# A change to a kernel

A Trainium2 kernel in raw Bass. Each change is traced through the code before it is run; then its result is given, and at the end why.

## The inputs

From the reference program:

~~~python
kernel_name = 'mk_gps_d1_gnn_r8_0c1124'
~~~

The reference program's inputs, by name, type and shape:

~~~text
x: float32 [2500, 512]
src: int32 [80000]
dst: int32 [80000]
L0_gnn_W_e: float32 [8, 512, 64]
L0_gnn_W_r: float32 [8, 512, 64]
L0_gnn_a: float32 [8, 320]
L0_mix_W_in: float32 [512, 512]
L0_mix_b_in: float32 [512]
L0_mix_Wq: float32 [64, 32]
L0_mix_Wk: float32 [64, 32]
L0_mix_Wv: float32 [64, 64]
L0_mix_W_out: float32 [512, 512]
L0_mix_b_out: float32 [512]
L0_ffn_gate_w: float32 [8, 512]
L0_ffn_w1: float32 [8, 256, 512]
L0_ffn_w2: float32 [8, 512, 256]
L0_ffn_w3: float32 [8, 256, 512]
L0_ffn_sw1: float32 [256, 512]
L0_ffn_sw2: float32 [512, 256]
~~~

## The kernel

This version passes the check below. Parts that the changes do not touch are left out, as marked.

~~~python
import concourse.bass as bass
from concourse import mybir
from contextlib import ExitStack
F32 = mybir.dt.float32
BF16 = mybir.dt.bfloat16
I32 = mybir.dt.int32
ALU = mybir.AluOpType
ACT = mybir.ActivationFunctionType
AX = mybir.AxisListType
N, E, F, HEADS, D = 2500, 80000, 512, 8, 64
SLICE, EXPERTS, INNER = 32, 8, 256
P = 128
L = 125
NB = N // L
KF = F // P
GROUP = 2
GE = GROUP * P
CHUNKS = P // HEADS
STRIP = P // KF
MAX_GROUPS = (E + NB * (GE - 1)) // GE
PIECE_GROUPS = -(-MAX_GROUPS // CHUNKS)
GROUPS = PIECE_GROUPS * CHUNKS
ST = GROUPS * GROUP
EP = ST * P
PIECE = EP // CHUNKS
PT = PIECE // P
ROW_BITS = P.bit_length() - 1
ROW_SETS = -(-E // (P * P))
SORT_BITS = ROW_BITS * 2 + (ROW_SETS - 1).bit_length()
LANE_AFTER = [m % 2 for m in range(SORT_BITS - ROW_BITS)]
EDGE_COLS = E // P
V_SETS = 3
V_ROWS = GROUPS // V_SETS
# ... lines 34 to 40 stand in the diff
R = D // KF
PARTS = 3
PART_LOADS = 4
EW = F + HEADS
RECS = 4
RESIDUAL_STORES = 5
BIG = 1e38
# ... lines 48 to 50 left out
    def link(ins):
        count[0] += 1
        ins.then_inc(sem, 1)
        eng.wait_ge(sem, base + count[0])
    link.count = count
# ... lines 56 to 75 left out
def in_turns(eng, turns, steps, bufs):
    last = max(behind for behind, _ in steps)
# ... lines 78 to 99 left out
def clear_semaphores(nc, sems):
    with nc.Block() as block:
        @block.gpsimd
        def _(pool):
# ... lines 104 to 110 stand in the diff
            return ctx.enter_context(nc.sbuf_tensor(name, shape, dt))
        def ps(name, shape):
            return ctx.enter_context(nc.psum_tensor(name, shape, F32))
        sems = []
# ... lines 115 to 118 left out
        def of_space(size, dt=F32):
            taken[0] += size
            part = space[:, taken[0] - size:taken[0]]
# ... lines 122 to 129 left out
        src_i, dst_i = early[:, 0:EDGE_COLS].bitcast(I32), early[:, EDGE_COLS:2 * EDGE_COLS].bitcast(I32)
# ... lines 131 to 136 left out
        spread = early[0:V_ROWS, 0:2 * GROUPS].rearrange("p (i c v) -> p i c v", i=2, c=V_SETS)
        merged_i = early[0:V_ROWS, 0:V_SETS * GE].bitcast(I32).rearrange("p (c x) -> p c x", c=V_SETS)
        key_i, source_i = (early[:, V_SETS * GE + h * ST:V_SETS * GE + (h + 1) * ST].bitcast(I32) for h in range(2))
        source = early[:, V_SETS * GE + 2 * ST:V_SETS * GE + 3 * ST]
        ids_begin = V_SETS * GE + 3 * ST
        local_b = early[0:V_ROWS, ids_begin:ids_begin + V_SETS * GE // 2].bitcast(BF16).rearrange("p (c x) -> p c x", c=V_SETS)
        row_of = of_space(ST).rearrange("p (v j) -> p v j", j=GROUP)
        row_parts = [of_space(PARTS * EW // 2)[0:L, :].bitcast(BF16).rearrange("p (s c) -> p s c", s=PARTS) for h in range(2)]
        late = sb("sort_rows", [P, KF * F])
# ... lines 146 to 152 stand in the diff
        qt_all, kt_all = sb("qt_all", [P, 2, N]), sb("kt_all", [P, 2, N])
        flat_q, flat_k = (one[:, :, :].rearrange("p g n -> p (g n)") for one in (qt_all, kt_all))
        w_in_t = flat_q[:, 0:KF * F].rearrange("p (c f) -> p c f", c=KF)
        w_in = flat_k[:, 0:KF * F].rearrange("p (k f) -> p k f", k=KF)
# ... lines 157 to 172 left out
        head_row_i, head_row = sb("head_row_i", [P, 1], I32), sb("head_row", [P, 1])
# ... lines 174 to 177 left out
        parity_i, parity = sb("parity_i", [P, 1], I32), sb("parity", [P, 1])
# ... lines 179 to 184 left out
        v_iota, row_iota = sb("v_iota", [P, V_SETS]), sb("row_iota", [P, ROW_SETS])
        passed, moved = sb("passed", [P, V_SETS, NB - 1]), sb("moved", [P, V_SETS, NB - 1])
        block_of, group_of, beyond = sb("block_of", [P, V_SETS]), sb("group_of", [P, V_SETS]), sb("beyond", [P, V_SETS])
        ends = sb("list_ends", [1, 2], I32)
# ... lines 189 to 191 left out
        iotas_ready, consts_ready, ends_set, edges_in, zeroed = (sem(n) for n in ("iotas_ready", "consts_ready", "ends_set", "edges_in", "zeroed"))
        w_in_in, mix_in, w_r_in, w_e_in, a_in, w_out_in = (sem(n) for n in ("w_in_in", "mix_in", "w_r_in", "w_e_in", "a_in", "w_out_in"))
# ... lines 194 to 200 left out
        pick_set, keys_picked, map_done, merged_out = (sem(n) for n in ("pick_set", "keys_picked", "map_done", "merged_out"))
# ... lines 202 to 211 left out
        block = block_ctx.enter_context(nc.Block())
# ... lines 213 to 222 left out
        @block.sync
        def _(sp):
            sp.dma_start(src_i, a["src"].rearrange("(p t) -> p t", t=EDGE_COLS)).then_inc(edges_in, 16)
            sp.dma_start(dst_i, a["dst"].rearrange("(p t) -> p t", t=EDGE_COLS)).then_inc(edges_in, 16)
            x_rows = a["x"].rearrange("(t p) f -> p t f", p=L)
            for i in range(X_PARTS):
# ... lines 229 to 236 stand in the diff
                sp.wait_ge(u_set, t + 1)
                sp.dma_start(tab_v[cols(t), :], row_v[t % 2][0:L, :]).then_inc(rows_out[t % 2], 16)
# ... lines 239 to 245 stand in the diff
                sp.wait_ge(rows_out[h], 48 * (NB // 2))
            sp.wait_ge(qk_done, NB)
            sp.wait_ge(merged_out, 64)
            per = NB // PART_LOADS
            for i in range(PART_LOADS):
                sp.dma_start(parts[:, i * per:(i + 1) * per, :, :].rearrange("p b s c -> p b (s c)"),
                             tab_parts[i * per * L:(i + 1) * per * L, :].rearrange("(b p) c -> p b c", p=L)).then_inc(parts_in, 16)
            sp.wait_ge(parts_in, 16 * PART_LOADS)
        @block.gpsimd
        def _(pool):
            g_ = nc.gpsimd
            g_.memset(wqk2[:, :], 0.0)
            g_.memset(wv2[:, :], 0.0).then_inc(zeroed, 1)
            g_.iota(row[:, :], pattern=[[1, P]], base=0, channel_multiplier=0, allow_small_or_imprecise_dtypes=True).then_inc(iotas_ready, 1)
            g_.iota(col[:, :], pattern=[[1, 1]], base=0, channel_multiplier=1, allow_small_or_imprecise_dtypes=True).then_inc(iotas_ready, 1)
            g_.memset(ones[:, :], 1.0).then_inc(consts_ready, 1)
            g_.memset(eps[:, :], 1e-5)
            g_.iota(parity_i[:, :], pattern=[[1, 1]], base=0, channel_multiplier=1).then_inc(iotas_ready, 1)
            g_.iota(row_iota[:, :], pattern=[[P, ROW_SETS]], base=0, channel_multiplier=1, allow_small_or_imprecise_dtypes=True).then_inc(iotas_ready, 1)
            g_.iota(v_iota[:, :], pattern=[[V_ROWS, V_SETS]], base=0, channel_multiplier=1, allow_small_or_imprecise_dtypes=True).then_inc(iotas_ready, 1)
# ... lines 266 to 272 stand in the diff
            g_.tensor_scalar(half_prd, a_row[:, :, 4, :], 0.5, None, ALU.mult).then_inc(square_link, 1)
            pool.wait_ge(fold_kept, 2)
            pool.wait_ge(w_e_in, 16 * KF)
            g_.tensor_tensor(product[0], w_e, a_part(0), ALU.mult).then_inc(product_set, 1)
            g_.tensor_tensor(product[1], w_e, a_part(1), ALU.mult).then_inc(product_set, 1)
            pool.wait_ge(w_r_in, 16 * KF)
            pool.wait_ge(term_set, 1)
            g_.tensor_tensor(product[0], w_r, a_part(2), ALU.mult).then_inc(product_set, 1)
# ... lines 281 to 283 left out
            def square(t):
# ... lines 285 to 288 left out
                g_.tensor_tensor(in_place_order(squares[0:L, t % 2, :]), h_r, h_r, ALU.mult).then_inc(square_link, 1)
                pool.wait_ge(square_link, t + 2)
                flat = squares[0:L, t % 2, :].rearrange("p (h d) -> p h d", h=HEADS)
                g_.tensor_tensor(flat, flat, half_prd[0:L, :, :], ALU.mult).then_inc(squares_set, 1)
            def subtract(t, part):
                if part == 0:
# ... lines 295 to 297 left out
                    g_.tensor_tensor(rest[0:L, t % 2, :], row_v[t % 2][0:L, 0:F], row_parts[t % 2][:, 0, 0:F], ALU.subtract).then_inc(rest1_set, 1)
                else:
                    pool.wait_ge(part1_set, t + 1)
                    g_.tensor_tensor(rest[0:L, t % 2, :], rest[0:L, t % 2, :], row_parts[t % 2][:, 1, 0:F], ALU.subtract).then_inc(rest2_set, 1)
            for t in range(NB):
                square(t)
                subtract(t, 0)
                if t >= 1:
                    subtract(t - 1, 1)
            subtract(NB - 1, 1)
        @block.vector
        def _(dve):
# ... lines 310 to 317 left out
            rows = [late[:, h * WIDE:(h + 1) * WIDE] for h in range(2)]
            v.memset(rows[0][:, EDGE_COLS:WIDE], float(PAD_RECORD))
# ... lines 320 to 324 left out
            v.tensor_scalar(limit[:, :], row[:, 1:NB + 1], float(L * KEY), None, ALU.mult)
            v.tensor_scalar(first_head[:, :], row[0:1, :], float(SLICE), None, ALU.is_lt)
            v.tensor_scalar(head_row_i[:, :], head_row_i[:, :], D.bit_length() - 1, None, ALU.logical_shift_right)
# ... lines 328 to 333 left out
            v.tensor_tensor(of_even[:, :], ones[:, :], of_odd[:, :], ALU.subtract)
            dve.wait_ge(edges_in, 32)
            link(v.scalar_tensor_tensor(rows[0][:, 0:EDGE_COLS], src_i, float(KEY), dst_i, ALU.mult, ALU.add))
# ... lines 337 to 392 left out
            def table():
# ... lines 394 to 396 left out
                link(v.tensor_tensor(count[:, :], head_count[:, :], tail_count[:, 0:NB], ALU.subtract))
# ... lines 398 to 437 left out
            def normalize(t, done):
                v.tensor_scalar(xn[t % 2][:, :], x_sb[:, t, :], moments[:, t, 0:1], rstd[:, t:t + 1], ALU.subtract, ALU.mult).then_inc(done, 1)
            def shift_q(t):
# ... lines 441 to 444 left out
                v.tensor_tensor(q_exp[:, :, :], q, q_max[:, :].unsqueeze(2).broadcast_to([L, HEADS, SLICE]), ALU.subtract).then_inc(q_shifted, 1)
# ... lines 446 to 532 left out
            for t in range(NB):
                dve.wait_ge(mix_done, t + 1)
                v.tensor_tensor(x_sb[:, t, :], (ps_xt, ps_qk, ps_sq)[t % 3][0:L, :], x_sb[:, t, :], ALU.add).then_inc(mix_added, 1)
        @block.tensor
        def _(pe):
# ... lines 538 to 562 left out
            def turn_lanes(m):
                at, sets = m % 2 * ROW_BITS % 2, sets_of(m)
# ... lines 565 to 595 left out
            def spread_table():
                pe.wait_ge(spread_set, 1)
                t_.matmul(ps_mirror[:, 0:GROUPS], ones[0:V_ROWS, :], spread[:, 0, :, :].rearrange("p c v -> p (c v)"), start=True, stop=True)
                t_.matmul(ps_plain[:, 512:512 + GROUPS], ones[0:V_ROWS, :], spread[:, 1, :, :].rearrange("p c v -> p (c v)"), start=True, stop=True).then_inc(spread_done, 1)
# ... lines 600 to 727 left out
        def _(act):
# ... lines 729 to 755 left out
            def reverse_rows(m):
                sets, at = sets_of(m), m % 2 * ROW_BITS % 2
                first = ROW_SETS - 1 if last_merge(m) else 0
                act.wait_ge(rows_sorted, m + 1)
                sc.copy(backward[:, first:sets, :], by_row[at][:, first:sets, ::-1]).then_inc(rows_reversed, 1)
# ... lines 761 to 856 left out
            act.wait_ge(kvw_done, 1)
            act.wait_ge(rows_out[0], 48 * (NB // 2))
            act.wait_ge(rows_out[1], 48 * (NB // 2))
            sc.copy(kvw[:, 0, :], ps_hr[:, :])
# ... lines 861 to 867 stand in the diff
    TURNS = GROUPS // TURN
    assert TURNS * TURN == GROUPS and GROUP == 2 and ID_GROUPS * ID_SETS == TURN
    HALF = EW // 2
    with ExitStack() as ctx:
        def sb(name, shape, dt=F32):
            return ctx.enter_context(nc.sbuf_tensor(name, shape, dt))
        def ps(name, shape, dt=F32):
            return ctx.enter_context(nc.psum_tensor(name, shape, dt))
        def sem(name):
            return ctx.enter_context(nc.semaphore(name))
# ... lines 878 to 880 left out
        ids = [sb(f"edge_ids{s}", [L, ID_GROUPS * GE], BF16) for s in range(ID_SETS)]
        onehot_t = sbs("source_onehot_t", [L, GROUP, P], BF16)
        w, w_abs = rows, sbs("w_abs", [P, KF, GE])
        z = sbs("z", [P, KF, GE])
        score = sbs("score", [P, GE])
        a_abs, prd, minus_prd = sb("a_abs", [P, KF]), sb("prd", [P, KF]), sb("minus_prd", [P, KF])
        tiny, corner = sb("tiny", [P, KF]), sb("corner", [P, KF])
        head_i, head_f = sb("head_i", [P, 1], I32), sb("head_f", [P, 1])
        head_sum, head_weight = sb("head_sum", [P, STRIP]), sb("head_weight", [P, KF, STRIP])
        ps_w = ps("ps_w", [P, KF, GE])
# ... lines 891 to 901 left out
        block = ctx.enter_context(nc.Block())
        @block.sync
        def _(sp):
            for tile, part in ((a_abs, 3), (prd, 4)):
                for h in range(HEADS):
                    sp.dma_start(tile[h * R:(h + 1) * R, :], a["L0_gnn_a"][h, part * D:(part + 1) * D].rearrange("(c r) -> r c", r=R),
# ... lines 908 to 917 stand in the diff
                    sp.wait_ge(score_kept, t * BUFS + (h + 1))
                    for c in range(KF):
                        sp.dma_start(scores[c * HEADS:(c + 1) * HEADS, DS((BUFS * t + h) * GE, GE)],
                                     score[h][c * STRIP:c * STRIP + HEADS, :]).then_inc(score_out[h], 16)
                for h in range(BUFS):
                    sp.wait_ge(score_out[h], t * (16 * KF) + 16 * KF)
                    sp.sem_inc(score_free, 1)
        @block.gpsimd
        def _(pool):
            nc.gpsimd.iota(head_i[:, :], pattern=[[1, 1]], base=0, channel_multiplier=1).then_inc(iota_set, 1)
            for n in range(GROUPS):
                q = n % RING
                if n >= RING:
                    pool.wait_ge(summed, n - RING + 1)
                for j in range(GROUP):
                    tile = n * GROUP + j
                    nc.gpsimd.indirect_dma_start(rows[q][:, j, :], None, tab_v,
                                                 bass.IndirectOffsetOnAxis(ap=edge["dst"][:, tile:tile + 1], axis=0)).then_inc(gathered[q], 16)
        @block.vector
        def _(dve):
# ... lines 938 to 940 left out
            link(v.tensor_scalar(head_i[:, :], head_i[:, :], R.bit_length() - 1, None, ALU.logical_shift_right))
# ... lines 942 to 956 left out
            def locate(n, q, turn):
                at_least(dve, ids_in[q // ID_GROUPS], turn * 16 + 16)
                at_least(dve, expanded, (n - BUFS + 1) * GROUP)
                x = q % ID_GROUPS * GE
                v.tensor_scalar(onehot_t[q % BUFS][:, :, :].rearrange("p j e -> p (j e)"), ids[q // ID_GROUPS][:, x:x + GE], col[0:L, 0:1], None, ALU.is_equal).then_inc(located, 1)
            def differ(n, q, turn, j):
# ... lines 963 to 965 left out
                v.tensor_tensor(w[q % RING][:, j, :].rearrange("p (a b) -> p a b", a=2), rows[q % RING][:, j, :].rearrange("p (a b) -> p a b", a=2),
                                ps_u[j][:, :, 0:HALF], ALU.subtract).then_inc(differed, 1)
# ... lines 968 to 971 left out
            def multiply(n, q, turn):
# ... lines 973 to 975 left out
                for c in range(KF):
                    ins = v.scalar_tensor_tensor(z[h][:, c, :], w_abs[h][:, c, :], corner[:, c:c + 1], w_abs[h][:, c, :], ALU.subtract, ALU.mult)
                ins.then_inc(z_set, 1)
            in_turns(v, TURNS, ((2, differ_first), (2, differ_second), (4, multiply), (0, locate)), TURN)
        @block.tensor
        def _(pe):
            pe.wait_ge(vectors_set, 1)
            pe.wait_ge(parts_in, 16 * PART_LOADS)
            block_of = {}
            def expand(n, q, j, b):
                at_least(pe, located, n + 1)
                at_least(pe, differed, n * GROUP + j - 1)
                for half in range(2):
                    for part in range(PARTS):
                        rows_of_part = parts[:, DS(b, 1), part, half * HALF:(half + 1) * HALF].rearrange("p o c -> p (o c)")
                        ins = nc.tensor.matmul(ps_u[j][:, half, 0:HALF], onehot_t[q % BUFS][:, j, :], rows_of_part, start=part == 0, stop=part == PARTS - 1)
                ins.then_inc(expanded, 1)
            def expand_first(n, q, turn):
                block_of[q] = pe.value_load(group_block[0:1, DS(n, 1)], min_val=0, max_val=NB - 1)
# ... lines 995 to 1004 left out
            def add_heads(n, q, turn):
# ... lines 1006 to 1008 left out
                for c in range(KF):
                    strip = ps_heads[q % 2][c * STRIP:(c + 1) * STRIP, 0:GE]
# ... lines 1011 to 1016 left out
        @block.scalar
        def _(act):
            sc = nc.scalar
            def fetch_ids(n, q, turn):
                if q % ID_GROUPS == 0:
                    at_least(act, located, n - TURN + ID_GROUPS)
                    act.dma_start(ids[q // ID_GROUPS][:, :], local_ids[DS(n, ID_GROUPS), :].rearrange("g x -> (g x)").partition_broadcast(L)).then_inc(ids_in[q // ID_GROUPS], 16)
            def magnitudes(n, q, turn):
                h = q % BUFS
                at_least(act, turned, n + 1)
                at_least(act, z_set, n - BUFS + 1)
                sc.activation(w_abs[h][:, :, :], ps_w[:, :, :], ACT.Abs).then_inc(abs_set, 1)
            def keep_scores(n, q, turn):
                at_least(act, summed, n + 1)
# ... lines 1031 to 1047 stand in the diff
        carries, carry_p = sb("carries", [HEADS, CHUNKS, 2]), sb("carry_p", [P, 2])
        BATCH = 4
        batches = [(i, min(BATCH, PT - i)) for i in range(0, PT, BATCH)]
        STRETCH = 4 * BATCH
        stretches = [(i * P, min(i + STRETCH, PT) * P) for i in range(0, PT, STRETCH)]
        ps_t = [ctx.enter_context(nc.psum_tensor(f"ps_weight_t{h}", [P, BATCH, P], F32)) for h in range(2)]
        scores_in = [sem(f"scores_in{k}") for k in range(KF)]
        link_s, ends_set, ends_out, pieces_in = sem("softmax_link"), sem("ends_set"), sem("ends_out"), sem("pieces_in")
        carries_set, carries_out, carry_in = sem("carries_set"), sem("carries_out"), sem("carry_in")
        shifted, exped = sem("shifted"), sem("exped")
        turned, kept = [sem(f"weights_turned{h}") for h in range(2)], [sem(f"weights_kept{h}") for h in range(2)]
        block = ctx.enter_context(nc.Block())
        @block.sync
        def _(sp):
            for k, part in enumerate(score_parts):
                sp.dma_start(part, scores[k * HEADS:(k + 1) * HEADS, :].rearrange("h (c x) -> (h c) x", c=CHUNKS)).then_inc(scores_in[k], 16)
            sp.wait_ge(ends_set, 1)
            sp.dma_start(carry[0:P, :], ends[:, :]).then_inc(ends_out, 16)
            sp.wait_ge(ends_out, 16)
            sp.dma_start(pieces[:, :, :], carry[0:P, :].rearrange("(h c) k -> h c k", c=CHUNKS)).then_inc(pieces_in, 16)
            sp.wait_ge(carries_set, 1)
# ... lines 1069 to 1081 stand in the diff
            v.tensor_tensor_scan(in_first, reset[:, 0:PIECE], floor, 0.0, ALU.add, ALU.max)
            link(v.tensor_tensor_scan(in_last[:, ::-1], reset[:, 1:PIECE + 1][:, ::-1], floor, 0.0, ALU.add, ALU.max))
            v.tensor_copy(ends[:, 2:3], in_first[:, PIECE - 1:PIECE])
            v.tensor_copy(ends[:, 3:4], in_last[:, 0:1])
            for k in range(1, KF):
                dve.wait_ge(scores_in[0], 16)
# ... lines 1088 to 1113 stand in the diff
                act.wait_ge(shifted, n + 1)
                nc.scalar.activation(alpha[:, begin:end], alpha[:, begin:end], ACT.Exp).then_inc(exped, 1)
                for b, (i, size) in enumerate(batches):
                    if begin <= i * P < end:
                        act.wait_ge(turned[b % 2], b // 2 + 1)
                        for x in range(size):
                            ins = nc.scalar.copy(weights[:, :, i + x, :], ps_t[b % 2][:, x, :].rearrange("p (h c) -> p c h", h=HEADS))
                        ins.then_inc(kept[b % 2], 1)
        @block.tensor
        def _(pe):
            for b, (i, size) in enumerate(batches):
                pe.wait_ge(exped, i // STRETCH + 1)
                if b >= 2:
                    pe.wait_ge(kept[b % 2], b // 2)
                for x in range(size):
                    ins = nc.tensor.transpose(ps_t[b % 2][:, x, :], alpha[:, (i + x) * P:(i + x + 1) * P], const["ident"][:, :])
                ins.then_inc(turned[b % 2], 1)
def gather_messages(nc, const, edge, group_block, weights, tab_e, sums, denominators):
    row = const["row"]
# ... lines 1133 to 1135 left out
    with ExitStack() as ctx:
        def sb(name, shape, dt=F32):
            return ctx.enter_context(nc.sbuf_tensor(name, shape, dt))
        def sem(name):
            return ctx.enter_context(nc.semaphore(name))
# ... lines 1141 to 1153 left out
        tile_weights = weights.rearrange("p c i h -> p (c i) h")
        block = ctx.enter_context(nc.Block())
        @block.gpsimd
        def _(pool):
            for n in range(GROUPS):
                q = n % RING
                if n >= RING:
                    pool.wait_ge(messages_set, n - RING + 1)
                for j in range(GROUP):
                    tile = n * GROUP + j
                    nc.gpsimd.indirect_dma_start(rows[q][:, j, :], None, tab_e,
                                                 bass.IndirectOffsetOnAxis(ap=edge["dst"][:, tile:tile + 1], axis=0)).then_inc(gathered[q], 16)
        @block.vector
        def _(dve):
# ... lines 1168 to 1173 left out
            def weigh(n, q, turn):
# ... lines 1175 to 1177 left out
                v.tensor_tensor(onehot[h][:, :, :], node_row[q // RING].unsqueeze(1).broadcast_to([P, GROUP, L]),
                                edge["local"][:, DS(n * GROUP, GROUP)].unsqueeze(2).broadcast_to([P, GROUP, L]), ALU.is_equal)
# ... lines 1180 to 1184 left out
            def add_up(n, q, turn):
                b = dve.value_load(group_block[0:1, DS(n, 1)], min_val=0, max_val=NB - 1)
                at_least(dve, summed, n + 1)
                at_least(dve, added, n)
                total = sums[:, DS(b, 1), :].rearrange("p o f -> p (o f)")
                v.tensor_tensor(total, ps_sum[q % BUFS][:, :], total, ALU.add)
                den = denominators[:, DS(b, 1), :].rearrange("p o h -> p (o h)")
                v.tensor_tensor(den, ps_den[q % BUFS][:, 0:HEADS], den, ALU.add).then_inc(added, 1)
            in_turns(v, TURNS, ((0, weigh), (2, add_up)), TURN)
        @block.tensor
        def _(pe):
            def add_edges(n, q, turn):
                h = q % BUFS
                at_least(pe, messages_set, n + 1)
                at_least(pe, added, n - BUFS + 1)
                for j in range(GROUP):
                    nc.tensor.matmul(ps_sum[h][:, :], onehot[h][:, j, :], messages[h][:, j, :], start=j == 0, stop=j == GROUP - 1)
                    ins = nc.tensor.matmul(ps_den[h][:, 0:HEADS], onehot[h][:, j, :],
                                           tile_weights[:, DS(n * GROUP + j, 1), :].rearrange("p o h -> p (o h)"),
                                           start=j == 0, stop=j == GROUP - 1)
                ins.then_inc(summed, 1)
            in_turns(nc.tensor, TURNS, ((0, add_edges),), TURN)
        @block.scalar
        def _(act):
            act.wait_ge(rows_laid, 1)
            def lay_weights(n, q, turn):
                if q % RING == 0:
                    at_least(act, messages_set, n - RING)
                    nc.scalar.copy(laid[q // RING], tile_weights[:, DS(n * GROUP, RING * GROUP), :].rearrange("p j h -> p (j h)")).then_inc(weights_laid, 1)
            in_turns(nc.scalar, TURNS, ((0, lay_weights),), TURN)
def route_and_share(nc, a, const, ffn, x_sb, sums, denominators, spare, raw_space, idle, tokens, tab_x, tab_r, residual_out, lists):
    ident, tri, ones, row, eps = (const[k] for k in ("ident", "tri", "ones", "row", "eps"))
    IH = INNER // P
    CHUNK = 4
# ... lines 1219 to 1228 left out
    with ExitStack() as ctx:
        def sb(name, shape, dt=F32):
            return ctx.enter_context(nc.sbuf_tensor(name, shape, dt))
        def ps(name, shape):
            return ctx.enter_context(nc.psum_tensor(name, shape, F32))
        def sem(name):
            return ctx.enter_context(nc.semaphore(name))
# ... lines 1236 to 1274 left out
        block = ctx.enter_context(nc.Block())
# ... lines 1276 to 1281 left out
        def _(sp):
            sp.dma_start(gate_rows, a["L0_ffn_gate_w"]).then_inc(s["gate_in"], 16)
            def load(m):
                name, e = MATRICES[m]
                if m >= RAWS:
                    sp.wait_ge(weights_turned, m - RAWS + 1)
                whole = a[name][e, :, :] if name in ("L0_ffn_w1", "L0_ffn_w2", "L0_ffn_w3") else a[name]
                rows = raw[m % RAWS].rearrange("p (k i) -> p k i", k=KF) if wide(m) else raw[m % RAWS].rearrange("p (i f) -> p i f", f=F)
                sp.dma_start(rows, whole.rearrange("(k p) f -> p k f", p=P)).then_inc(loaded[m % RAWS], 16)
            for m in range(RAWS):
                load(m)
            sp.wait_ge(s["filled"], 1)
            for one in lists:
                sp.dma_start(one.rearrange("(p c) o -> p (c o)", c=TOKEN_TILES), fill[:, :]).then_inc(s["fill_out"], 16)
            for m in range(RAWS, len(MATRICES)):
                load(m)
            per = NB // RESIDUAL_STORES
            for i in range(RESIDUAL_STORES):
                sp.wait_ge(s["y_added"], (i + 1) * per)
                sp.dma_start(tab_r[i * per * L:(i + 1) * per * L, :].rearrange("(t p) f -> p t f", p=L), x_sb[:, i * per:(i + 1) * per, :]).then_inc(residual_out, 16)
        @block.gpsimd
        def _(pool):
            nc.gpsimd.memset(fill[:, :], PAD_RECORD).then_inc(s["filled"], 1)
            nc.gpsimd.iota(ids[:, :], pattern=[[L, NB]], base=0, channel_multiplier=1)
            nc.gpsimd.iota(tile_iota[:, :], pattern=[[1, TOKEN_TILES]], base=0, channel_multiplier=0, allow_small_or_imprecise_dtypes=True).then_inc(s["iotas"], 1)
            pool.wait_ge(s["iotas"], 1)
            for n in range(NB):
                pool.wait_ge(s["staged_set"], n + 1)
                nc.gpsimd.dma_start(tab_x[n * L:(n + 1) * L, :], staged[n % STAGED]).then_inc(xn2_out[n % STAGED], 16)
            for q in range(STAGED):
                pool.wait_ge(xn2_out[q], 16 * (NB // STAGED))
            pool.wait_ge(s["fill_out"], 16 * RECS)
            pool.wait_ge(s["slots_set"], 1)
            for t in range(NB):
                j = t % RECS
                if t >= RECS:
                    pool.wait_ge(written[j], 16 * (t // RECS))
                nc.gpsimd.indirect_dma_start(lists[j], bass.IndirectOffsetOnAxis(ap=tokens["slot"][:, t:t + 1], axis=0),
                                             ids[:, t:t + 1], None).then_inc(written[j], 16)
            for j, one in enumerate(lists):
                pool.wait_ge(written[j], 16 * (NB // RECS))
                nc.gpsimd.dma_start(listed[:, j, :], one.rearrange("(c p) o -> c (p o)", p=P)).then_inc(s["listed_in"], 16)
        @block.vector
        def _(dve):
# ... lines 1326 to 1332 left out
            def share_out(c):
                at, heads = slice(c * CHUNK, (c + 1) * CHUNK), slice(c * CHUNK * HEADS, (c + 1) * CHUNK * HEADS)
                by_head = sums[:, at, :].rearrange("p b (h d) -> p (b h) d", d=D)
                link(v.tensor_tensor(by_head, by_head, inverse[:, heads].unsqueeze(2).broadcast_to([L, CHUNK * HEADS, D]), ALU.mult))
            def add_up(c):
                at = slice(c * CHUNK, (c + 1) * CHUNK)
# ... lines 1339 to 1346 left out
            def normalize(c):
# ... lines 1348 to 1351 left out
                for t in tiles(c):
# ... lines 1353 to 1355 left out
                    v.tensor_scalar(staged[t % STAGED], x_sb[:, t, :], moments[:, t, 0:1], rstd[:, t:t + 1], ALU.subtract, ALU.mult).then_inc(s["staged_set"], 1)
# ... lines 1357 to 1380 left out
            v.tensor_tensor(ahead[:, :, :], running[:, :, :], routed[:, :, :], ALU.subtract).then_inc(s["prefix_set"], 1)
# ... lines 1382 to 1398 left out
            for t in range(NB):
                dve.wait_ge(s["y_done"], t + 1)
                v.tensor_tensor(x_sb[:, t, :], ps_y[t % 2][0:L, :], x_sb[:, t, :], ALU.add).then_inc(s["y_added"], 1)
# ... lines 1402 to 1410 left out
        def _(pe):
            t_ = nc.tensor
            def turn_matrix(m):
# ... lines 1414 to 1416 left out
                for half in range(IH):
                    for k in range(KF):
                        at = k * INNER + half * P if wide(m) else half * F + k * P
# ... lines 1420 to 1482 left out
        def _(act):
            sc = nc.scalar
            def keep_matrix(m):
# ... lines 1486 to 1489 left out
                for half in range(IH):
# ... lines 1491 to 1498 left out
                    else:
                        at = (name == "L0_ffn_w3") * INNER + half * P
                        ins = sc.copy(ffn["up"][:, :, e, at:at + P], columns)
                ins.then_inc(weights_kept, 1)
            def deviate(c):
                act.wait_ge(s["var"], c + 1)
                at = slice(c * CHUNK, (c + 1) * CHUNK)
                sc.activation(deviation[:, at], moments[:, at, 1], ACT.Sqrt, bias=eps[0:L, 0:1]).then_inc(s["dev"], 1)
# ... lines 1507 to 1553 left out
def run_experts(nc, const, ffn, tokens, tab_x, tab_r, residual_out, out):
    ident = const["ident"]
    LAST = TOKEN_TILES - 1
    with ExitStack() as ctx:
        def sb(name, shape, dt=F32):
            return ctx.enter_context(nc.sbuf_tensor(name, shape, dt))
        def ps(name):
            return ctx.enter_context(nc.psum_tensor(name, [P, F], F32))
        def sem(name):
            return ctx.enter_context(nc.semaphore(name))
# ... lines 1564 to 1569 left out
        block = ctx.enter_context(nc.Block())
        @block.gpsimd
        def _(pool):
            for t in range(TOKEN_TILES + 3):
                if t < TOKEN_TILES:
                    pool.wait_ge(s["turned"], t + 1)
                    nc.gpsimd.indirect_dma_start(rows[:, :], None, tab_x, bass.IndirectOffsetOnAxis(ap=tokens["id"][:, t:t + 1], axis=0)).then_inc(s["gathered"], 16)
                if t == 2:
                    pool.wait_ge(residual_out, 16 * RESIDUAL_STORES)
                if t >= 3:
                    pool.wait_ge(s["y_set"], t - 1)
                if 2 <= t <= TOKEN_TILES + 1:
                    nc.gpsimd.indirect_dma_start(residual[:, :], None, tab_r, bass.IndirectOffsetOnAxis(ap=tokens["id"][:, t - 2:t - 1], axis=0)).then_inc(s["residual_in"], 16)
                if t >= 3:
                    nc.gpsimd.indirect_dma_start(out, bass.IndirectOffsetOnAxis(ap=tokens["place"][:, t - 3:t - 2], axis=0), y[:, :], None,
                                                 bounds_check=N - 1, oob_is_err=False).then_inc(s["y_out"], 16)
            pool.wait_ge(s["y_out"], 16 * TOKEN_TILES)
        @block.vector
        def _(dve):
            v = nc.vector
            for n in ("turned", "h_turned", "hidden_set", "y_set"):
                dve.sem_inc(s[n], 1)
            def activate(t):
                dve.wait_ge(s["tanh_set"], t + 1)
                v.scalar_tensor_tensor(gate[:, :], gate[:, :], 1.0, ps_up[:, 0:INNER], ALU.add, ALU.mult).then_inc(s["gated"], 1)
                dve.wait_ge(s["gated"], t + 1)
                dve.wait_ge(s["h_turned"], t + 1)
                v.tensor_tensor(hidden[:, :], ps_up[:, INNER:2 * INNER], gate[:, :], ALU.mult).then_inc(s["hidden_set"], 1)
            def add_residual(t):
                dve.wait_ge(s["y_done"], t + 2)
                dve.wait_ge(s["residual_in"], t * 16 + 16)
                if not isinstance(t, int) or t > 0:
                    dve.wait_ge(s["y_out"], t * 16)
                v.tensor_tensor(y[:, :], ps_y[:, :], residual[:, :], ALU.add).then_inc(s["y_set"], 1)
            activate(0)
            activate(1)
            add_residual(0)
            with v.Fori(2, TOKEN_TILES) as t:
                activate(t)
                add_residual(t - 1)
            add_residual(LAST)
        @block.tensor
        def _(pe):
# ... lines 1613 to 1654 left out
        @block.scalar
        def _(act):
# ... lines 1657 to 1677 left out
                keep_x(t + 1)
                keep_hidden(t)
            tanh(LAST)
            keep_hidden(LAST)
# ... lines 1682 to 1688 stand in the diff
    tab_x, tab_r = dram("token_rows_in", [N, F]), dram("residual_rows", [N, F])
    token_lists = [dram(f"token_list{j}", [TOK_ROWS, 1], I32) for j in range(RECS)]
    scores, carry = dram("scores", [KF * HEADS, EP]), dram("carry", [2 * P, 4])
    with ExitStack() as ctx:
        def sb(name, shape, dt=F32):
            return ctx.enter_context(nc.sbuf_tensor(name, shape, dt))
        def sem(name):
            return ctx.enter_context(nc.semaphore(name))
        const = make_constants(nc, sb)
        edge = {"dst": sb("edge_dst", [P, ST], I32), "local": sb("edge_local", [P, ST])}
        group_block = sb("group_block", [1, GROUPS], I32)
        x_sb = sb("x_sb", [L, NB, F])
        assert NB * PARTS * EW <= 2 * (NB * F + CHUNKS * PT * HEADS)
# ... lines 1702 to 1716 stand in the diff
        idle = [edge["local"][:, :], edge["dst"][:, :].bitcast(F32)]
        tokens = {"slot": sb("token_slot", [L, NB], I32), "expert": sb("token_expert", [1, TOKEN_TILES], I32), "id": sb("token_id", [P, TOKEN_TILES], I32),
                  "place": sb("token_place", [P, TOKEN_TILES], I32)}
        residual_out = sem("residual_out")
        route_and_share(nc, a, const, ffn, x_sb, sums, denominators, sums_space[:, EXPERTS * INNER // P * F:NB * F], weights_space, idle, tokens, tab_x, tab_r, residual_out, token_lists)
        run_experts(nc, const, ffn, tokens, tab_x, tab_r, residual_out, out)
# ... lines 1723 to 1740 left out
~~~

## The check

Each version is built for the chip and then run in the instruction-level simulator with its race detector on. The run must end, and the outputs must be finite and agree with the reference within bounds. A version can fail by a data race, a semaphore race, a deadlock, NaN or inf, wrong values, a read of memory that it has not written, or a refusal by the build. The simulator fills memory that was never written with NaN and refuses most reads of bytes that still belong to an earlier tile. The race detector takes semaphore waits and drains, with what follows from them, as order. Queue order serves between TensorE's matmuls and transposes, except in the row-tile case below; on another engine it does not order a compute instruction's write after an earlier compute instruction's read, whatever the distance. It also counts as data races, when nothing orders them, two engines on one PSUM bank and 32-partition quadrant, reads included; two matmuls from different row tiles of one tiling mode into one bank and quadrant; and two Pool instructions in which different Q7 cores both read or both write the same 16 partitions, the cores being counted from each operand's start partition. A wait on an engine's compute instruction covers its earlier compute instructions. Most reads of SBUF or PSUM bytes last written under another tensor's name are refused, padding included.

## Change 1, to the kernel above

~~~diff
--- before.py
+++ after.py
@@ -34,7 +34,8 @@
 assert EDGE_COLS * P == E and V_ROWS * V_SETS == GROUPS and ROW_SETS == 5
 assert ROW_SETS * P * P >= E + GE
 KEY = 4096
-PAD_RECORD = (KEY - 1) * KEY
+PAD_SOURCE = KEY - 1
+PAD_RECORD = PAD_SOURCE * KEY
 ROUND = 12582912.0
 TOKEN_TILES = (N + EXPERTS * (P - 1)) // P
 TOK_ROWS = TOKEN_TILES * P
@@ -104,7 +105,7 @@
             first, last = sems[0].num, sems[-1].num
             assert [one.num for one in sems] == list(range(first, last + 1))
             pool.sem_clear(range(first, last + 1))
-def sort_and_project(nc, a, const, edge, group_block, merged, x_sb, space, tab_v, tab_e, tab_parts, parts, parts_in, local_ids):
+def sort_and_project(nc, a, const, edge, group_block, sources, x_sb, space, tab_v, tab_e, tab_parts, parts, parts_in, local_ids):
     ident, ones, eps, row, rowb, identb, tri, col = (const[k] for k in ("ident", "ones", "eps", "row", "rowb", "identb", "tri", "col"))
     with ExitStack() as ctx:
         def sb(name, shape, dt=F32):
@@ -146,7 +147,7 @@
         by_row = [late[:, h * WIDE:(h + 1) * WIDE].rearrange("p (a x) -> p a x", x=P) for h in range(2)]
         upper = late[:, 2 * WIDE:2 * WIDE + WIDE // 2].rearrange("p (a x) -> p a x", x=P // 2)
         block_row = late[:, 5 * WIDE // 2:5 * WIDE // 2 + GROUPS]
-        source_of = late[0:V_ROWS, 0:V_SETS * GE].bitcast(I32).rearrange("p (c x) -> p c x", c=V_SETS)
+        source_of = merged_i
         w_out = late[:, :].rearrange("p (k f) -> p k f", k=KF)
         final = by_row[0]
         w_v = sb("w_v", [P, KF, F])
@@ -229,8 +230,8 @@
                 at = slice(i * TILES_A_PART, (i + 1) * TILES_A_PART)
                 sp.dma_start(x_sb[:, at, :], x_rows[:, at, :]).then_inc(x_in[i], 16)
             sp.wait_ge(ends_set, 1)
-            sp.dma_start(merged[0:1, :], ends[:, 0:1]).then_inc(merged_out, 16)
-            sp.dma_start(merged[EP + 1:EP + 2, :], ends[:, 1:2]).then_inc(merged_out, 16)
+            sp.dma_start(sources[0:1, :], ends[:, 0:1]).then_inc(merged_out, 16)
+            sp.dma_start(sources[EP + 1:EP + 2, :], ends[:, 1:2]).then_inc(merged_out, 16)
             for t in range(NB):
                 sp.wait_ge(he_kept, t + 1)
                 sp.dma_start(tab_e[cols(t), :], row_e[0:L, t % 2, :]).then_inc(rows_out[t % 2], 16)
@@ -239,7 +240,7 @@
                 sp.wait_ge(part2_set, t + 1)
                 sp.dma_start(tab_parts[cols(t), :], row_parts[t % 2].rearrange("p s c -> p (s c)")).then_inc(rows_out[t % 2], 16)
             sp.wait_ge(map_done, 1)
-            sp.dma_start(merged[1:1 + EP, :].rearrange("(c v x) o -> v c (x o)", c=V_SETS, v=V_ROWS), merged_i[:, :, :]).then_inc(merged_out, 16)
+            sp.dma_start(sources[1:1 + EP, :].rearrange("(c v x) o -> v c (x o)", c=V_SETS, v=V_ROWS), source_of[:, :, :]).then_inc(merged_out, 16)
             sp.dma_start(local_ids.rearrange("(c v) x -> v c x", c=V_SETS), local_b[:, :, :]).then_inc(merged_out, 16)
             sp.dma_start(w_out, a["L0_mix_W_out"].rearrange("(k p) f -> p k f", p=P)).then_inc(w_out_in, 16)
             for h in range(2):
@@ -266,7 +267,7 @@
             g_.iota(head_row_i[:, :], pattern=[[1, 1]], base=0, channel_multiplier=1).then_inc(iotas_ready, 1)
             g_.iota(head_col[:, :, :], pattern=[[-2, 2], [1, P // SLICE], [0, SLICE]], base=0, channel_multiplier=0,
                     allow_small_or_imprecise_dtypes=True).then_inc(iotas_ready, 1)
-            g_.memset(ends[:, :], PAD_RECORD).then_inc(ends_set, 1)
+            g_.memset(ends[:, :], PAD_SOURCE).then_inc(ends_set, 1)
             def a_part(i):
                 return a_row[:, :, i, :].unsqueeze(1).broadcast_to([P, KF, HEADS, D])
             pool.wait_ge(a_in, 16)
@@ -861,7 +862,7 @@
             sc.copy(kvw[:, 1, :], ps_he[:, :]).then_inc(kvw_kept, 1)
         block_ctx.close()
         clear_semaphores(nc, sems)
-def score_edges(nc, a, const, edge, group_block, tab_v, parts, parts_in, scores, merged, keys, keys_in, local_ids):
+def score_edges(nc, a, const, edge, group_block, tab_v, parts, parts_in, scores, sources, keys, keys_in, local_ids):
     ident, row, col = const["ident"], const["row"], const["col"]
     BUFS, RING, TURN = 3, 6, 12
     ID_GROUPS, ID_SETS = 3, 4
@@ -908,10 +909,10 @@
                                  allow_slow_non_contiguous=True).then_inc(vectors_in, 16)
             for h in range(HEADS):
                 rows_of_head = slice(h * CHUNKS, (h + 1) * CHUNKS)
-                sp.dma_start(keys[rows_of_head, 1:PIECE + 1], merged[1:1 + EP, :].rearrange("(c x) o -> c (x o)", c=CHUNKS)).then_inc(keys_in, 16)
-                sp.dma_start(keys[rows_of_head, 0:1], merged[0:EP, :].rearrange("(c x) o -> c (x o)", c=CHUNKS)[:, 0:1],
+                sp.dma_start(keys[rows_of_head, 1:PIECE + 1], sources[1:1 + EP, :].rearrange("(c x) o -> c (x o)", c=CHUNKS)).then_inc(keys_in, 16)
+                sp.dma_start(keys[rows_of_head, 0:1], sources[0:EP, :].rearrange("(c x) o -> c (x o)", c=CHUNKS)[:, 0:1],
                              allow_slow_non_contiguous=True).then_inc(keys_in, 16)
-                sp.dma_start(keys[rows_of_head, PIECE + 1:PIECE + 2], merged[2:2 + EP, :].rearrange("(c x) o -> c (x o)", c=CHUNKS)[:, PIECE - 1:PIECE],
+                sp.dma_start(keys[rows_of_head, PIECE + 1:PIECE + 2], sources[2:2 + EP, :].rearrange("(c x) o -> c (x o)", c=CHUNKS)[:, PIECE - 1:PIECE],
                              allow_slow_non_contiguous=True).then_inc(keys_in, 16)
             with nc.sync.Fori(0, GROUPS // BUFS) as t:
                 for h in range(BUFS):
@@ -1031,17 +1032,18 @@
                 at_least(act, score_free, n - BUFS + 1)
                 sc.copy(score[q % BUFS][:, :], ps_heads[q % 2][:, 0:GE]).then_inc(score_kept, 1)
             in_turns(sc, TURNS, ((9, magnitudes), (0, fetch_ids), (11, keep_scores)), TURN)
-def softmax_weights(nc, const, scores, keys, keys_in, carry, weights, from_left, sums, denominators):
+def softmax_weights(nc, const, scores, keys, keys_in, carry, weights, sums_space, denominators):
     with ExitStack() as ctx:
         def sb(name, shape, dt=F32):
             return ctx.enter_context(nc.sbuf_tensor(name, shape, dt))
         def sem(name):
             return ctx.enter_context(nc.semaphore(name))
         reset = sb("reset", [P, PIECE + 1])
-        alpha, from_right, in_last = sb("alpha", [P, PIECE]), sb("from_right", [P, PIECE]), sb("in_last", [P, PIECE], BF16)
+        alpha, highest, in_last = sb("alpha", [P, PIECE]), sb("highest", [P, PIECE]), sb("in_last", [P, PIECE], BF16)
         in_first = keys[:, 0:PIECE].bitcast(F32)
+        from_left = sums_space[:, 0:PIECE]
         lowest = sb("lowest", [P, 1])
-        score_parts = (alpha[:, :], from_right[:, :], from_left, weights.rearrange("p c i h -> p (c i h)"))
+        score_parts = (alpha[:, :], highest[:, :], from_left, weights.rearrange("p c i h -> p (c i h)"))
         ends = sb("ends", [P, 4])
         pieces = sb("pieces", [HEADS, CHUNKS, 4])
         state = sb("state", [HEADS, CHUNKS, 2])
@@ -1069,13 +1071,18 @@
             sp.dma_start(carry[P:2 * P, 0:2].rearrange("(h c) k -> h c k", c=CHUNKS), carries[:, :, :]).then_inc(carries_out, 16)
             sp.wait_ge(carries_out, 16)
             sp.dma_start(carry_p[:, :], carry[P:2 * P, 0:2]).then_inc(carry_in, 16)
+        @block.gpsimd
+        def _(pool):
+            nc.gpsimd.memset(denominators[:, :, :], 0.0)
+            nc.gpsimd.memset(sums_space[:, PIECE:NB * F], 0.0)
+            pool.wait_ge(ends_set, 1)
+            nc.gpsimd.memset(sums_space[:, 0:PIECE], 0.0)
         @block.vector
         def _(dve):
             v = nc.vector
             link = linker(dve, link_s)
             dve.wait_ge(keys_in, 16 * 3 * HEADS)
             v.memset(lowest[:, :], -BIG)
-            link(v.tensor_scalar(keys[:, :], keys[:, :], KEY.bit_length() - 1, None, ALU.logical_shift_right))
             link(v.tensor_tensor(reset[:, :], keys[:, 1:PIECE + 2], keys[:, 0:PIECE + 1], ALU.not_equal))
             link(v.tensor_scalar(reset[:, :], reset[:, :], -BIG, None, ALU.mult))
             floor = lowest[:, 0:1].broadcast_to([P, PIECE])
@@ -1088,26 +1095,23 @@
                 dve.wait_ge(scores_in[k], 16)
                 link(v.tensor_tensor(score_parts[0], score_parts[0], score_parts[k], ALU.add))
             link(v.scalar_tensor_tensor(alpha[:, :], alpha[:, :], 0.2, alpha[:, :], ALU.mult, ALU.max))
-            v.tensor_tensor_scan(from_left[:, :], reset[:, 0:PIECE], alpha[:, :], -BIG, ALU.add, ALU.max)
-            link(v.tensor_tensor_scan(from_right[:, ::-1], reset[:, 1:PIECE + 1][:, ::-1], alpha[:, ::-1], -BIG, ALU.add, ALU.max))
+            link(v.tensor_tensor_scan(from_left[:, :], reset[:, 0:PIECE], alpha[:, :], -BIG, ALU.add, ALU.max))
+            link(v.tensor_tensor_scan(highest[:, ::-1], reset[:, 1:PIECE + 1][:, ::-1], from_left[:, ::-1], -BIG, ALU.add, ALU.max))
             v.tensor_copy(ends[:, 0:1], from_left[:, PIECE - 1:PIECE])
-            link(v.tensor_copy(ends[:, 1:2], from_right[:, 0:1]))
+            link(v.tensor_copy(ends[:, 1:2], highest[:, 0:1]))
             dve.sem_inc(ends_set, 1)
-            link(v.tensor_tensor(from_right[:, :], from_left[:, :], from_right[:, :], ALU.max))
             dve.wait_ge(pieces_in, 16)
             v.tensor_tensor_scan(state[:, :, 0], pieces[:, :, 2], pieces[:, :, 0], -BIG, ALU.add, ALU.max)
             v.tensor_tensor_scan(state[:, ::-1, 1], pieces[:, ::-1, 3], pieces[:, ::-1, 1], -BIG, ALU.add, ALU.max)
             link(v.memset(carries[:, :, :], -BIG))
             v.tensor_copy(carries[:, 1:CHUNKS, 0], state[:, 0:CHUNKS - 1, 0])
             v.tensor_copy(carries[:, 0:CHUNKS - 1, 1], state[:, 1:CHUNKS, 1]).then_inc(carries_set, 1)
-            v.memset(denominators[:, :, :], 0.0)
             dve.wait_ge(carry_in, 16)
             for begin, end in stretches:
                 at = slice(begin, end)
-                link(v.scalar_tensor_tensor(from_right[:, at], in_first[:, at], carry_p[:, 0:1], from_right[:, at], ALU.add, ALU.max))
-                link(v.scalar_tensor_tensor(from_right[:, at], in_last[:, at], carry_p[:, 1:2], from_right[:, at], ALU.add, ALU.max))
-                v.tensor_tensor(alpha[:, at], alpha[:, at], from_right[:, at], ALU.subtract).then_inc(shifted, 1)
-            v.memset(sums[:, :, :], 0.0)
+                link(v.scalar_tensor_tensor(highest[:, at], in_first[:, at], carry_p[:, 0:1], highest[:, at], ALU.add, ALU.max))
+                link(v.scalar_tensor_tensor(highest[:, at], in_last[:, at], carry_p[:, 1:2], highest[:, at], ALU.add, ALU.max))
+                v.tensor_tensor(alpha[:, at], alpha[:, at], highest[:, at], ALU.subtract).then_inc(shifted, 1)
         @block.scalar
         def _(act):
             for n, (begin, end) in enumerate(stretches):
@@ -1682,7 +1686,7 @@
 def program(nc, a, out):
     def dram(name, shape, dt=F32):
         return nc.dram_tensor(name, shape, dt, kind="Internal").ap()
-    merged = dram("sorted_records", [EP + 2, 1], I32)
+    sources = dram("sorted_sources", [EP + 2, 1], I32)
     local_ids = dram("local_ids", [GROUPS, GE], BF16)
     tab_v, tab_e = dram("target_rows", [N, EW]), dram("message_rows", [N, F])
     tab_parts = dram("source_parts", [N, PARTS * EW], BF16)
@@ -1702,15 +1706,15 @@
         edge_space, denominators = sb("edge_space", [P, NB * F + CHUNKS * PT * HEADS]), sb("denominators", [L, NB, HEADS])
         parts = edge_space[0:L, 0:NB * PARTS * EW // 2].bitcast(BF16).rearrange("p (b s c) -> p b s c", b=NB, s=PARTS)
         parts_in = sem("parts_in")
-        sort_and_project(nc, a, const, edge, group_block, merged, x_sb, edge_space[:, :], tab_v, tab_e, tab_parts, parts, parts_in, local_ids)
+        sort_and_project(nc, a, const, edge, group_block, sources, x_sb, edge_space[:, :], tab_v, tab_e, tab_parts, parts, parts_in, local_ids)
         sums_space = edge_space[:, 0:NB * F]
         weights_space = edge_space[:, NB * F:NB * F + CHUNKS * PT * HEADS]
         weights = weights_space.rearrange("p (c i h) -> p c i h", c=CHUNKS, h=HEADS)
         sums = sums_space[0:L, :].rearrange("p (b f) -> p b f", b=NB)
         keys_in = sem("keys_in")
         with nc.sbuf_tensor("keys", [P, PIECE + 2], I32) as keys:
-            score_edges(nc, a, const, edge, group_block, tab_v, parts, parts_in, scores, merged, keys, keys_in, local_ids)
-            softmax_weights(nc, const, scores, keys, keys_in, carry, weights, sums_space[:, 0:PIECE], sums, denominators)
+            score_edges(nc, a, const, edge, group_block, tab_v, parts, parts_in, scores, sources, keys, keys_in, local_ids)
+            softmax_weights(nc, const, scores, keys, keys_in, carry, weights, sums_space, denominators)
         gather_messages(nc, const, edge, group_block, weights, tab_e, sums, denominators)
         ffn = {"up": sb("up_t", [P, KF, EXPERTS, 2 * INNER]), "down": sums_space[:, 0:EXPERTS * INNER // P * F].rearrange("p (e i f) -> p e i f", e=EXPERTS, f=F),
                "gate_up": sb("gate_up_t", [P, KF, EXPERTS + INNER]), "shared_down": sb("shared_down_t", [P, INNER // P, F])}
~~~

### Trace

1. Hunks in order.
   - Constants: `PAD_SOURCE = KEY - 1`; `PAD_RECORD` keeps its value.
   - `sort_and_project`: the parameter `merged` becomes `sources`.
   - `source_of` moves from `late[0:V_ROWS, 0:V_SETS * GE]` onto `merged_i`, in `early`.
   - SP stores `ends` and now `source_of` to the DRAM list; waits are unchanged.
   - Pool's `memset(ends)` writes `PAD_SOURCE`.
   - `score_edges`: loads `keys` from `sources`.
   - `softmax_weights`: new signature, `from_right` becomes `highest`, and `from_left` is cut from `sums_space`. A Pool block with three memsets is added. The shift of `keys` goes, the second scan reads `from_left`, and the max and two DVE memsets go.
   - `program`: renames and passes `sums_space`.

2. Constants by hand. `MAX_GROUPS` = (80000 + 20·255)//256 = 332, `PIECE_GROUPS` = 21, `GROUPS` = 336, `ST` = 672, `EP` = 86016, `PIECE` = 5376, `PT` = 42, `V_ROWS` = 112. `sums_space` is 20·512 = 10240 columns, and `weights_space` is 16·42·8 = 5376. So `from_left` is columns 0 to 5375 and `sums_space[:, PIECE:NB * F]` is columns 5376 to 10239: in bounds and disjoint.

3. Does the DRAM list hold the same keys as before? Formerly records were stored and `keys` was shifted right by `KEY.bit_length() - 1` = 12. The end sentinels were `PAD_RECORD >> 12` = 4095, and `PAD_SOURCE` is 4095, so the sentinels agree. The body now comes from `source_of`, whose producing line is left out. By its name, dtype and shape (I32, 112 × 3 × 256, identical to `merged_i`) it holds the shifted record. That line is unseen.

4. Is the alias of `source_of` onto `merged_i` safe? A shift with input and output at identical addresses reads each element before it writes that element. The harm would need a later reader wanting the full record in `merged_i`. The printed reader was the SP store, which now wants the source. The target column comes from `key_i`, and `key_i` and `source_i` are separate ranges starting at column 768 of `early`. `local_b` starts at `ids_begin` = 768 + 2016 = 2784, with no overlap. Any other reader would be in omitted lines, and no printed line shows one.

5. Is the store ordered after the write of `source_of`? SP does `sp.wait_ge(map_done, 1)` and then stores `source_of` and `local_b`. `local_b` must be finished by `map_done`, and local ids are node numbers within a block, so they follow from the source. The increment's line is left out. Its position after the ids is what the second store already needs. The count `merged_out` 64 is still four DMAs: two ends, the list and the ids. `w_out` is loaded into `late` afterwards; `source_of` no longer lives there, which removes a hazard.

6. `keys` loads: three DMAs per head, 8 heads, 24·16 = 384, and `dve.wait_ge(keys_in, 16 * 3 * HEADS)` = 384. With the shift gone, the first reader is the `not_equal` on I32 into `reset`, directly behind that wait. Values up to 4095 are exact in fp32. The `lowest` memset used to be covered by the shift's link; `link(v.tensor_tensor(reset...` now follows it, and a wait on a later instruction covers earlier ones. `in_first` overwrites `keys` after two links, so the readers are done.

7. Does the new scan give the right maximum? `from_left[t]` is the running maximum of the segment from its start in the piece. The reverse scan does state = max(state + reset[t+1], from_left[t]). Take a segment 3, 7, 5: `from_left` is 3, 7, 7, and reversed it gives 7, 7, 7, which is the segment maximum everywhere. The removed max of the two one-sided scans gave the same value. At a boundary, state − 1e38 loses to any score. The initial −1e38 with a reset gives −2e38, which is finite in fp32. `ends[:, 1:2]` from `highest[:, 0:1]` is the first segment's maximum, as `from_right[:, 0]` was. The carries therefore stay equal.

8. Order of those DVE instructions. The first scan is now linked, so the second reads finished bytes. The second is linked before the `ends` copies. The later stretches read `highest` after that link and more waits. Nothing after the copies reads `from_left`: the max that did is removed, and the stretch loop uses `in_first`, `in_last`, `carry_p`, `highest` and `alpha`.

9. Can Pool's last memset of columns 0:5376 race with DVE or a DMA? Pool waits `ends_set` 1. DVE issues `dve.sem_inc(ends_set, 1)` after `link(v.tensor_copy(ends[:, 1:2]...`, whose wait covers the scans, both `ends` copies and the `score_parts` adds. The PSUM page of the Trainium skill warns that an increment on a sequencer instruction does not mark completion of earlier work. Here the link's `wait_ge` on an engine-attached increment stands before it, so the warning is met. The DMA into `from_left` was awaited by `scores_in[2]`. This access is closed by that link.

10. The two unwaited Pool memsets at block start. `denominators` has no other printed user in the earlier phases. Columns 5376:10240 overlap `parts` (15600 columns), which PE reads in `score_edges`. The order must come from the end of that Block. SP's loads into `from_left` and `weights` at the start of this block, without a wait, overwrite the same `parts`. The DMAs touch only 0:5376 and the weights space, disjoint from Pool's columns.

11. Do the zeros reach `gather_messages` in order? Pool's memsets carry no increment, and DVE's `add_up` reads `sums` and `denominators`. The Block end must order them. ACT's last writes of `weights` in this block increment `kept`, whose final values nothing waits on, and PE in the next block reads `tile_weights` without such a wait. The Block end does complete every engine's compute for every other; Pool now has a body in this Block like the rest.

12. Legality. Pool memsets of fp32 SBUF operands start at partition 0 and touch no PSUM. The GPSIMD page warns that consecutive Pool instructions are no barrier between Q7 cores, but the three memsets write disjoint bytes and all start at partition 0. The integer 4095 goes into an I32 tile. Pool's wait adds no cycle: DVE reaches the increment without needing Pool. SP and Pool both wait on `ends_set`, which has one increment.

13. Names of bytes: `from_left`, `weights` and `sums` are all views of `edge_space`, so there is no read under another name. `highest` is first written by the score DMA, waited on by `scores_in[1]`. SBUF sizes are unchanged.

14. Weighing: no printed line gives a fault. The riskiest new access is Pool's `memset(sums_space[:, 0:PIECE], 0.0)`, closed by the linked copy before `dve.sem_inc(ends_set, 1)`. What remains is the unseen producer of `source_of`, now in place, where a later hidden reader of `merged_i` would give wrong values. The forecast is a pass.

Verdict before the run: it passes the check (chance of passing: 87 in 100).

### Result

The version passed the check. It also gave the right result on a Trainium2 chip.

## Why change 1 passed

A near version failed with a data race:

~~~text
RaceCondition: Single-core race (core 0)
WRITE(sort_rows) without proper synchronization with prior op READ(sort_rows) that updates merged_out to 48, but this WRITE only waited on merged_out >= 0. Both are SDMA packets (numbered per (queue, engine) ring, over the whole run, in the order their producers registered them): prior is packets on HWDGE queue of SP (qSPDynamicHW) engines 0,1,2,3,4,5,6,7,8,9,10,11,12,13,14,15 (#68 on engine 0); current is packets on HWDGE queue of SP (qSPDynamicHW) engines 0,1,2,3,4,5,6,7,8,9,10,11,12,13,14,15 (#70 on engine 0): the two DMAs spray these bytes over their engines differently (or the simulator d [cut]
[cut]
~~~

From that version to this one:

~~~diff
--- before.py
+++ after.py
@@ -148,5 +148,5 @@
         upper = late[:, 2 * WIDE:2 * WIDE + WIDE // 2].rearrange("p (a x) -> p a x", x=P // 2)
         block_row = late[:, 5 * WIDE // 2:5 * WIDE // 2 + GROUPS]
-        source_of = late[0:V_ROWS, 0:V_SETS * GE].bitcast(I32).rearrange("p (c x) -> p c x", c=V_SETS)
+        source_of = merged_i
         w_out = late[:, :].rearrange("p (k f) -> p k f", k=KF)
         final = by_row[0]
~~~

The delicate place is SP's pair of DMAs behind `sp.wait_ge(map_done, 1)`. The store of `source_of` reads SBUF, and soon after it SP issues `sp.dma_start(w_out, ...)`, whose target is all of `late` (`sort_rows`). No wait on `merged_out` stands between them; `sp.wait_ge(merged_out, 64)` comes later.

In the near version `source_of` was a slice of `late`, so the store read `sort_rows` while the weight load could already overwrite it. The message names exactly this: a WRITE to `sort_rows` against a READ that updates `merged_out` to 48, which is the third of its four DMAs, with only `merged_out >= 0` waited on.

The rule is on the Trainium skill's page on DMA: nothing orders DMAs across the 16 engines, and one issuing queue is no substitute for the completion semaphore. The message adds that the two DMAs spray the bytes differently, or a second possibility whose text is cut off; the shapes fit the first, with 112 partitions read and 128 written.

`source_of = merged_i` puts the store's source in `early`, which `w_out` does not touch. The kernel before the change also kept `source_of` in `late`, but there the store read `merged_i`, so no printed DMA read stood open on `sort_rows`.

The added Pool memsets are held by the linked copy before `dve.sem_inc(ends_set, 1)` and by the Block ends.

The trace in hindsight. The forecast was right. Step 5 decided it: `w_out` is loaded into `late` afterwards, and `source_of` no longer lives there. It gave this half a sentence and did not say that no wait on `merged_out` separates the two DMAs, while step 14 ranked Pool's memset as riskier.

No count or ordering claim proves false, but step 5's "removes a hazard" holds only against the near version: in the kernel before the change the store read `merged_i`, so `source_of` in `late` was no open DMA read. Recounted: 332, 336, 672, 5376, 15600, 384 and 64 all hold.

Steps 3, 4 and 5 rested on left-out lines: the producer of `source_of`, any later reader of `merged_i`, and the place of the `map_done` increment. Steps 10 and 11 inferred what a Block end orders. The pass settles these doubts for this version.

To carry over. When a DMA's SBUF source is moved or swapped, check which later DMA on the same queue writes those bytes and whether a wait on the first one's completion semaphore stands between them; issue order on the queue does not count when the two DMAs spray the bytes over their engines differently.
